# Vector engine's one-hot and selector compares take their column numbers from a PSUM copy in the fused edge loop

A Trainium2 kernel in raw Bass, reviewed for correctness before it was run.

## The reference

~~~python
import numpy as np
import jax
import jax.numpy as jnp
def _softmax(x, axis=-1):
    return jax.nn.softmax(x, axis=axis)
def _gelu(x):
    return jax.nn.gelu(x, approximate=True)
def _silu(x):
    return jax.nn.silu(x)
def _sigmoid(x):
    return jax.nn.sigmoid(x)
def _layernorm(x, axis=-1, eps=1e-05):
    m = jnp.mean(x, axis=axis, keepdims=True)
    v = jnp.var(x, axis=axis, keepdims=True)
    return (x - m) / jnp.sqrt(v + eps)
def _scatter_add(tgt, idx, src, axis=0):
    return tgt.at[idx].add(src)
def _segment_sum(src, seg, n):
    return jax.ops.segment_sum(src, seg, n)
kernel_name = 'mk_gnn_resnorm_d1_gnn_r8_3df9fb'
def setup_inputs(seed: int=0):
    np.random.seed(seed)
    _w = jnp.asarray
    def _rec_inputs():
        import jax
        import jax.numpy as jnp
        _gk = jax.random.key(seed)
        x = -0.0006008 + 1.001 * jax.random.normal(jax.random.fold_in(_gk, 1), (6250, 128), jnp.float32)
        src = jax.random.randint(jax.random.fold_in(_gk, 2), (100000,), 0, 6250, jnp.int32)
        dst = jax.random.randint(jax.random.fold_in(_gk, 3), (100000,), 0, 6250, jnp.int32)
        _o = jnp.argsort(dst, stable=True)
        src = src[_o]
        dst = dst[_o]
        edge_attr_128 = 0.000167468 + 1.0002 * jax.random.normal(jax.random.fold_in(_gk, 11), (100000, 128), jnp.float32)
        return (x, src, dst, edge_attr_128)
    x, src, dst, edge_attr_128 = _rec_inputs()
    def _L0_gnn_setup():
        import jax, jax.numpy as jnp
        import numpy as np
        N_NODES = 2500
        N_EDGES = 40000
        D = 128
        LN_EPS = 1e-05
        key = jax.random.key(seed)
        k1, k2, k3, k4 = jax.random.split(key, 4)
        x = jax.random.normal(k1, (N_NODES, D), dtype=jnp.float32)
        edge_index = jax.random.randint(k2, (2, N_EDGES), 0, N_NODES, dtype=jnp.int64)
        edge_attr = jax.random.normal(k3, (N_EDGES, D), dtype=jnp.float32)
        W = jax.random.normal(k4, (3 * D, D), dtype=jnp.float32) / np.sqrt(3 * D)
        b = jnp.zeros((D,), dtype=jnp.float32)
        gamma = jnp.ones((D,), dtype=jnp.float32)
        beta = jnp.zeros((D,), dtype=jnp.float32)
        return {'x': x, 'edge_index': edge_index, 'edge_attr': edge_attr, 'W': W, 'b': b, 'gamma': gamma, 'beta': beta}
    _L0_gnn_all = _L0_gnn_setup()
    _L0_gnn_in = {k: v for k, v in _L0_gnn_all.items() if k in ('W', 'b', 'gamma', 'beta')}
    del _L0_gnn_all
    return {'x': x, 'src': src, 'dst': dst, 'edge_attr_128': edge_attr_128, 'L0_gnn_W': _L0_gnn_in['W'], 'L0_gnn_b': _L0_gnn_in['b'], 'L0_gnn_gamma': _L0_gnn_in['gamma'], 'L0_gnn_beta': _L0_gnn_in['beta']}
def reference(x, src, dst, edge_attr_128, L0_gnn_W, L0_gnn_b, L0_gnn_gamma, L0_gnn_beta):
    import jax
    import jax.numpy as jnp
    def _L0_gnn_ref(x, edge_index, edge_attr, W, b, gamma, beta):
        import jax, jax.numpy as jnp
        import numpy as np
        N_NODES = 2500
        N_EDGES = 40000
        D = 128
        LN_EPS = 1e-05
        row, col = (edge_index[0], edge_index[1])
        msg_in = jnp.concatenate([x[row], x[col], edge_attr], axis=-1)
        h = msg_in @ W + b
        mu = jnp.mean(h, axis=-1, keepdims=True)
        var = jnp.mean(jnp.square(h - mu), axis=-1, keepdims=True)
        h = (h - mu) * jax.lax.rsqrt(var + LN_EPS) * gamma + beta
        msg = jax.nn.relu(h)
        out = jax.ops.segment_sum(msg, row, num_segments=x.shape[0])
        return out
    edge_index = jnp.stack([src, dst])
    x = _layernorm(x + _L0_gnn_ref(x, edge_index, edge_attr_128, L0_gnn_W, L0_gnn_b, L0_gnn_gamma, L0_gnn_beta), axis=-1)
    return x
_drawn_inputs = setup_inputs
def setup_inputs(seed=0):
    import zlib
    import numpy as np
    out = dict(_drawn_inputs(seed))
    spreads = {'L0_gnn_b': (0.0, 0.1), 'L0_gnn_gamma': (1.0, 0.2), 'L0_gnn_beta': (0.0, 0.1)}
    factors = {}
    for name, (base, spread) in spreads.items():
        noise = np.random.default_rng([zlib.crc32(name.encode()), seed]).standard_normal(out[name].shape)
        drawn = base * np.exp(spread * noise) if base else spread * noise
        out[name] = jnp.asarray(drawn.astype(out[name].dtype))
    for name, factor in factors.items():
        out[name] = (out[name] * factor).astype(out[name].dtype)
    return out
~~~

## The kernel before

This version passed the check below.

Parts that the change does not touch are left out, as marked.

~~~python
import concourse.bass as bass
from concourse import mybir
from contextlib import ExitStack
F32 = mybir.dt.float32
BF16 = mybir.dt.bfloat16
I32 = mybir.dt.int32
ALU = mybir.AluOpType
ACT = mybir.ActivationFunctionType
AX = mybir.AxisListType
P = 128
D = 128
LN_EPS = 1e-5
COLS = 8
GE = P * COLS
HALF = GE // 2
ROW = D + 1
RING = 4
UNIT = 256
UJ = UNIT // P
SJ = 2 * UJ
AHEAD = 3
LEAD = 26
HS_RING = 8
FETCH = 4
FAR = 64
NONE = 600
WN = P // 3
WR = 3 * WN
DU = 7
DV = 8
DC = 16
def bass_gnn_resnorm(nc, x, src, dst, edge, W, b, gamma, beta, out):
    N = x.shape[0]
    E = src.shape[0]
    NB = -(-N // P)
    N_LAST = N - (NB - 1) * P
    NG = -(-E // GE)
    OVER = NG * GE - E
    C = NG * COLS
    BK = NB + 1
    NR = NG + 1
    NQ = -(-NB // 4)
    FUSED = 2 * NG - LEAD
    NLIST = 512
    W_MAX = NB * P - WN
    LEAST = -(-(E - NB * (UNIT - 1)) // UNIT)
    FIRST_FULL = (LEAD - 8) // 2
    IDLE = -(4 * FIRST_FULL - 4 - NB * (UNIT - 1) // UNIT)
    MOST = E // UNIT + IDLE
    PAIRS = 4
    LOOPED = -(-(FUSED + FETCH) // PAIRS) * PAIRS
    TRIP_ADD = NB + 1 - 2 * LOOPED + 2 * (PAIRS - 1)
    TRIP_SHIFT = 3
    MIN_TRIPS = (LEAST + TRIP_ADD) >> TRIP_SHIFT
    MAX_TRIPS = (MOST + TRIP_ADD) >> TRIP_SHIFT
# ... lines 56 to 58 left out
    STEPS = (FUSED + FETCH) // 2
    assert (FUSED + FETCH) % 2 == 0 and FIRST_FULL - 1 + STEPS <= NG and C % DC == 0 and DU * DV >= BK
    tabB = nc.dram_tensor("tabB", (NB * P, 3 * D), BF16)
    near = nc.dram_tensor("near", (NG, GE), BF16)
    rows = nc.dram_tensor("rows", (E + BK * UNIT + 2 * GE, ROW), F32)
# ... lines 64 to 71 left out
    with ctx:
        def sb(name, shape, dt=F32):
            return ctx.enter_context(nc.sbuf_tensor(name, shape, dt))
        def sem(name):
            return ctx.enter_context(nc.semaphore(name))
        def sems(name, n):
            return [sem(f"{name}{i}") for i in range(n)]
        bank = [ctx.enter_context(nc.psum_tensor(f"bank{i}", [P, 512], F32)) for i in range(8)]
# ... lines 80 to 107 left out
        U_MAX = 1.0625
        GAIN_MIN = 1e-30
# ... lines 110 to 137 left out
        SUMS, TABA, HS, PRE = NB * ROW, NB * 3 * D // 2, HS_RING // 2 * SJ * ROW, 2 * SJ * D
# ... lines 139 to 146 left out
        selT_room = room[:, SUMS + TABA + HS + PRE:SUMS + TABA + HS + PRE + 512].bitcast(BF16)
        selT = [selT_room[:, k * SJ * P:(k + 1) * SJ * P] for k in range(2)]
        assert SUMS + TABA + HS + PRE + 512 <= BK * C // 2
        a_left = pre_room[:, 0:512].rearrange("p (t d) -> p t d", t=4)
# ... lines 151 to 166 left out
        ent = small[:, at3:at3 + 8].rearrange("p (v c) -> p v c", v=2)
        assert at3 + 8 <= 2 * NLIST and 4 * NLIST <= HS
        r_row = pre_room[0:1, 512:512 + NLIST]
        too_far = below_end[0:1, 0:4 * STEPS].rearrange("o (k w) -> o k w", w=4)
# ... lines 171 to 176 left out
        B_ROOM = (DU + DV + 3) * C // 2
# ... lines 178 to 182 left out
        DM = DU * DC
# ... lines 184 to 198 left out
        hot_room = turn[:, 2 * HALF + GE:2 * HALF + GE + RING * COLS * BK // 2].bitcast(BF16)
        hot = [hot_room[:, k * COLS * BK:(k + 1) * COLS * BK].rearrange("p (j b) -> p j b", j=COLS) for k in range(RING)]
        src_i = turn[:, 0:C].bitcast(I32)
        near_out = turn[0:NG, 2 * HALF:2 * HALF + HALF].bitcast(BF16)
# ... lines 203 to 208 left out
        xT = late
        sel = [late[:, k * SJ * P:(k + 1) * SJ * P].rearrange("p (j n) -> p j n", j=SJ) for k in range(RING)]
        sel_top = [late[:, k * SJ * P:(k + 1) * SJ * P].bitcast(BF16).rearrange("p (j n h) -> p j n h", j=SJ, h=2)[:, :, :, 1] for k in range(RING)]
        MSG = RING * SJ * P
        msg_room = late[:, MSG:MSG + 2 * SJ * ROW].rearrange("p (k j c) -> p k j c", k=2, j=SJ)
        JUNK = MSG + 2 * SJ * ROW
        junk_room = late[:, JUNK:JUNK + 2 * SJ * D]
        MORE_HS = JUNK + 2 * SJ * D
        hs_high = [late[:, MORE_HS + k * SJ * ROW:MORE_HS + (k + 1) * SJ * ROW].rearrange("p (j c) -> p j c", j=SJ) for k in range(HS_RING // 2)]
        hs = hs_low + hs_high
        assert MORE_HS + HS_RING // 2 * SJ * ROW <= NB * P
        junk = [junk_room[:, k * SJ * D:(k + 1) * SJ * D].rearrange("p (j d) -> p j d", j=SJ) for k in range(2)]
        b_rows = late[:, 0:RING * COLS * 3 * D // 2].bitcast(BF16).rearrange("p (k j c) -> p k j c", k=RING, j=COLS)
        b_part = late[:, 0:RING * COLS * 3 * D // 2].bitcast(BF16).rearrange("p (k j v d) -> p k j v d", k=RING, j=COLS, v=3)
        b_whole = turn[:, 2 * HALF:2 * HALF + HALF].rearrange("p (j d) -> p j d", j=4)
        dst_i = near_bc[:].rearrange("p k e -> p (k e)").bitcast(I32)[:, 0:C]
        dst_idx = sb("dst_idx", [P, RING, COLS], I32)
        ssq = sb("ssq", [P, 2, SJ])
        std = sb("std", [P, 2, SJ])
        rstd = sb("rstd", [P, 2, SJ])
        CH = 7
        NCH = NB // CH
        ACT_CHUNKS = (2, 4)
        STD_LAG = 3
        y = sums[:, :, 0:D]
        y_small = p1[:, NB * D:NB * (D + 11)]
        ystat = y_small[:, 0:NB * 6].rearrange("p (t c) -> p t c", t=NB)
        ymv = y_small[:, NB * 6:NB * 8].rearrange("p (t c) -> p t c", t=NB)
        ystd = y_small[:, NB * 8:NB * 9]
        yrstd = y_small[:, NB * 9:NB * 10]
        yshift = y_small[:, NB * 10:NB * 11]
        B_BANK = (6, 7, 0, 1)
        E_BANK, H_BANK, T_BANK, A_BANK, O_BANK = 1, 2, 4, 5, 7
        ranks_ps = bank[0][:, 0:BK]
        turned = bank[T_BANK][:].bitcast(BF16)[:, 0:SJ * P]
        o_ps = [bank[k][:, 0:2 * ROW].rearrange("p (v c) -> p v c", v=2) for k in (O_BANK, H_BANK)]
        s_iota = sem("iotas_made")
        s_zero = sem("pool_constants_made")
        s_const = sem("dve_constants_made")
        s_idx_in = sem("src_loaded")
        s_dst_in = sem("dst_loaded")
        s_w = sem("weights_loaded")
        s_v = sem("gamma_loaded")
        s_vb = sem("other_vectors_loaded")
        s_x = sems("x_part_loaded", 6)
        s_xl = sem("x_last_loaded")
        s_dve = sem("dve_chain")
        s_wc = sem("weights_centred")
        s_bias = sem("bias_centred")
        s_idx_f = sem("indices_as_float")
        s_idx_t = sem("indices_turned")
# ... lines 260 to 286 left out
        s_lt = sem("units_by_group_turned")
        s_lr = sem("unit_of_each_place_known")
        s_lb = sem("unit_of_each_place_spread")
        s_fill0 = sem("last_pad_filled")
        s_l1 = sem("list_rows_made")
        s_l2 = sem("list_rows_picked")
        s_l3 = sem("list_entries_made")
        s_l4 = sem("list_entries_turned")
        s_list = sem("list_made")
        s_am = sem("a_multiplied")
        s_ahi = sem("a_high_made")
        s_ar = sem("a_rest_made")
        s_amid = sem("a_mid_made")
        s_alo = sem("a_low_made")
        s_ready = sem("summing_rooms_cleared")
        s_turn = sem("pool_turns")
        e_ready = sems("e_loaded", RING)
        e_turned = sem("e_turned")
        eT_ready = sem("eT_copied")
        w_ready = sems("window_loaded", RING)
        n_ready = sems("window_offsets_loaded", RING)
        b_sum = sem("b_parts_added")
        hdt_made = sem("dst_selectors_made")
        hot_made = sem("block_onehot_made")
        h_done = sem("edges_multiplied")
        rank_mm = sem("ranks_summed")
        rank_read = sem("ranks_read")
        rank_sum = sem("ranks_reduced")
        pos_ready = sem("positions_made")
        lo_ready = sem("node_numbers_staged")
        st_ready = sem("rows_staged")
# ... lines 318 to 323 left out
        n_selT = sem("selectors_turned")
        n_selTc = sem("selT_copied")
        n_a = sem("a_rows_selected")
        n_pre = sem("pre_made")
# ... lines 328 to 345 left out
        COUNTED = {4: (0, 17), 5: (17, 33), 6: (33, H2), 8: (H2, H2 + 17), 9: (H2 + 17, H2 + 33), 10: (H2 + 33, NG)}
        A_AT, LIST_AT = 11, 12
        assert A_AT + NQ <= LEAD - 1 and LIST_AT + 10 <= LEAD - FETCH
        U0 = 5
        U1 = (NG - 1) // RING - 1
        def below(n, d, lim):
            return isinstance(n, int) and n + d < lim
        def group_trips(eng, step):
            for g in range(RING * U0):
# ... lines 355 to 384 left out
        HS_TURN = FUSED + FETCH
# ... lines 386 to 397 left out
        def hs_free(s, lag, drained):
            ring = PAIRS if drained else HS_RING
            return None if below(s, lag, ring) else s + (lag - ring + 1)
        def o_at(s, c, lag):
# ... lines 402 to 410 left out
        def entry(eng, regs, table, s, top):
            eng.load(regs, table[0:1, bass.ds(s, 1), :].rearrange("o s v -> o (s v)"))
            return [eng.snap(r, min_val=0, max_val=top) for r in regs]
        def slot(c, lag):
            return (c + lag) % RING
        block = ctx.enter_context(nc.Block())
        @block.sync
        def _(sp):
# ... lines 419 to 426 left out
            def load_edges(g, k):
                last = isinstance(g, int) and g == NG - 1
                sp.dma_start(e_sb[:, k, :].rearrange("p (h e) -> p h e", h=2), edge_last if last else edge_groups[g]).then_inc(e_ready[k], 16)
            load_edges(0, 0)
            for q in range(NQ):
# ... lines 432 to 442 left out
            def fill_pad(bk):
                at = sp.value_load(pad_i[0:1, bk:bk + 1], min_val=0, max_val=E + NB * UNIT)
                sp.dma_start(rows_ap[bass.ds(at, UNIT), :].rearrange("(p j) c -> p (j c)", j=UJ),
                             fill_rows).then_inc(s_fill0 if bk == NB - 1 else s_fill, 16)
            regs = [sp.alloc_register(f"sp_off{v}") for v in range(2)]
            def landed(k, u):
                sp.wait_ge(st_free[k], (u + 1) * 16 * COLS)
            def load_pair(s, c, q, r, drained=False):
# ... lines 451 to 455 left out
                for v in range(2):
                    sp.dma_start(hs[kk][:, v * UJ:(v + 1) * UJ, :],
                                 rows_ap[bass.ds(at[v], UNIT), :].rearrange("(p j) c -> p j c", j=UJ)).then_inc(hs_ready[kk], 16)
            with sp.If_eq(groups_without_window(sp), 0):
                def load_near(g, k):
# ... lines 461 to 472 left out
                def step(g, k, u):
# ... lines 474 to 489 left out
                    for h in range(2):
# ... lines 491 to 494 left out
                        if s + FETCH == 0:
                            sp.wait_ge(s_list, 1)
                            sp.wait_ge(s_fill0, 16)
                            for gg in range(last_group - 3, last_group):
# ... lines 499 to 504 left out
            with sp.Else():
# ... lines 506 to 513 left out
                group_trips(sp, step)
                sp.wait_ge(s_list, 1)
                sp.wait_ge(s_fill0, 16)
                for k in range(RING):
# ... lines 518 to 543 left out
        def _(pool):
# ... lines 545 to 567 left out
            def scatter(g, k):
                pool.wait_ge(pos_ready, g + 1)
                pool.wait_ge(lo_ready, g + 1)
                early = isinstance(g, int) and g == 0
                pool.wait_ge(st_ready, 2 * g + (1 if early else 2))
                settle()
                for j in range(COLS):
# ... lines 575 to 601 left out
            for c in range(NCH):
                yc = y[:, c * CH:(c + 1) * CH, :]
                nc.gpsimd.tensor_tensor(yc, yc, gain[:].unsqueeze(1).to_broadcast([P, CH, D]), ALU.mult).then_inc(f_gain, 1)
        @block.tensor
        def _(pe):
# ... lines 607 to 650 left out
            def count_groups(lo, hi):
                pe.wait_ge(s_hot, 1 if hi <= NG // 2 else 2)
                pe.wait_ge(s_blo, NQ)
                for g in range(lo, hi):
# ... lines 655 to 658 left out
            def sum_counts():
                pe.wait_ge(s_cnt_r, 1)
                pe.matmul(bank[T_BANK][0:NR, 0:BK], upto[0:NR, 0:NR], cnt[:], start=True, stop=True).then_inc(s_cum, 1)
            x_turn(0)
            pe.wait_ge(s_idx_f, 1)
# ... lines 664 to 719 left out
            def turn_units():
                pe.wait_ge(s_l0, 1)
                pe.matmul(bank[T_BANK][0:1, 0:NR], t_now, ident[0:NR, 0:NR], start=True, stop=True).then_inc(s_lt, 1)
            def spread_places():
                pe.wait_ge(s_lr, 1)
# ... lines 725 to 754 left out
            def turn_selectors(s, c):
                pe.wait_ge(n_sel, s + 2)
                if not below(s, 1, 1):
                    pe.wait_ge(n_selTc, s + 1)
                for j in range(SJ):
                    mm = pe.transpose(turned[:, j * P:(j + 1) * P], sel_top[slot(c, 1)][:, j, :], ident_bf[:])
                mm.then_inc(n_selT, 1)
            def select_tile(s, c, at, jj):
                b2 = (c + 1) % 2
                if jj == 0:
                    pe.wait_ge(n_selTc, s + 2)
                    if not below(s, 1, 2):
                        pe.wait_ge(n_pre, s)
# ... lines 768 to 775 left out
            with pe.If_eq(groups_without_window(pe), 0):
# ... lines 777 to 797 left out
                def step(g, k, u):
                    for h in range(2):
                        s, c, q, r = pair_of(g, h)
                        if not below(s, 1, 0):
                            if below(s, 0, 0):
                                pe.wait_ge(s_list, 1)
                                pe.wait_ge(s_alo, NQ)
                            at = entry(pe, regs, blk_i, s + 1, NB - 1)
# ... lines 806 to 847 left out
            with pe.Else():
# ... lines 849 to 876 left out
                def step(s, c, q, r, on):
# ... lines 878 to 881 left out
                    if on(1):
                        turn_selectors(s, c)
                        select_a(s, c, at)
                pe.wait_ge(s_list, 1)
                pair_trips(pe, step)
            pe.wait_ge(st_ready, 2 * NG)
# ... lines 888 to 897 left out
        def _(act):
# ... lines 899 to 950 left out
            def copy_selT(s, c):
                b2 = (c + 1) % 2
                act.wait_ge(n_selT, s + 2)
                if not below(s, 1, 2):
                    act.wait_ge(n_a, s)
                nc.scalar.copy(selT[b2], turned).then_inc(n_selTc, 1)
            def squares(s, c):
                b2 = c % 2
# ... lines 959 to 1034 left out
        def _(dve):
# ... lines 1036 to 1040 left out
            dve.wait_ge(s_iota, 11)
            nc.vector.tensor_scalar(ident[:], iota_row[:], iota_col[:], None, ALU.is_equal).then_inc(s_const, 1)
            nc.vector.tensor_scalar(ident_bf[:], iota_row[:], iota_col[:], None, ALU.is_equal)
            nc.vector.tensor_scalar(minus_bf[:], iota_row[:], iota_col[:], -1.0, ALU.is_equal, ALU.mult)
# ... lines 1045 to 1070 left out
            link(nc.vector.tensor_scalar(w_mean[:], w_mean[:], 1.0 / D, None, ALU.mult))
            link(nc.vector.tensor_tensor(wc[:], w_sb, w_mean[:].unsqueeze(2).to_broadcast([P, 3, D]), ALU.subtract))
            dve.wait_ge(s_v, 16)
            link(nc.vector.tensor_scalar(sgn[:], gb, 0.0, 2.0, ALU.is_ge, ALU.mult))
            link(nc.vector.tensor_scalar(sgn[:], sgn[:], -1.0, None, ALU.add))
            nc.vector.tensor_tensor(wc[:], wc[:], sgn[:].unsqueeze(1).to_broadcast([P, 3, D]), ALU.mult).then_inc(s_wc, 1)
            x_copy(0)
            dve.wait_ge(s_idx_in, 48)
# ... lines 1079 to 1121 left out
            link(nc.vector.tensor_tensor(diagonal, bank[2][0:DM, 0:DV * DC].rearrange("p (v c) -> p v c", v=DV),
                                         same_col.unsqueeze(1).to_broadcast([DM, DV, DC]), ALU.mult))
            link(nc.vector.tensor_reduce(col_counts, diagonal, AX.X, ALU.add))
            nc.vector.tensor_tensor(spread, u_step.unsqueeze(2).to_broadcast([DM, DU, DV]),
                                    col_counts.unsqueeze(1).to_broadcast([DM, DU, DV]), ALU.mult).then_inc(s_spread, 1)
            x_copy(10)
            for h in range(2):
                a = nc.vector.tensor_scalar(near_out[:, h * HALF:(h + 1) * HALF].rearrange("g (j p) -> g p j", j=4),
                                            idx_f[:, 1, h * HALF:(h + 1) * HALF].rearrange("g (p j) -> g p j", j=4),
                                            w_low[:, h:h + 1], None, ALU.subtract)
                x_copy(11 + h)
            a.then_inc(s_near, 1)
            link(nc.vector.memset(dup[:], 0.0))
            repeats(0, 14)
            dve.wait_ge(s_tot, 1)
            link(nc.vector.tensor_scalar(room_of[:], bank[3][:, 0:BK], float(UNIT), None, ALU.add))
            link(nc.vector.tensor_tensor_scan(end_at[:], room_of[:], room_of[:], 0.0, ALU.add, ALU.bypass))
            nc.vector.tensor_tensor(start[:], end_at[:], room_of[:], ALU.subtract).then_inc(s_base, 1)
            nc.vector.tensor_scalar(pad_i[:], end_at[0:1, :], float(-UNIT), None, ALU.add).then_inc(s_pads, 1)
            dve.wait_ge(s_wbc, 1)
            link(nc.vector.tensor_copy(w_i[:], bank[2][0:1, 128:2 * NG + 129]))
            nc.vector.tensor_tensor(w_i[0:1, 2 * NG:2 * NG + 1], w_i[0:1, 2 * NG:2 * NG + 1], bank[2][0:1, 2 * NG + 129:2 * NG + 130], ALU.add).then_inc(s_wi, 1)
            def block_onehot(g, k):
                if not below(g, 0, RING):
                    dve.wait_ge(rank_mm, g - 2)
                nc.vector.tensor_tensor(hot[k], iota_blk[:].unsqueeze(1).to_broadcast([P, COLS, BK]),
                                        hi_bf[:, bass.ds(g * COLS, COLS)].unsqueeze(2).to_broadcast([P, COLS, BK]),
                                        ALU.is_equal).then_inc(hot_made, 1)
            block_onehot(0, 0)
            block_onehot(1, 1)
            dve.wait_ge(s_vb, 32)
            link(nc.vector.tensor_reduce(b_mean[:], vecs[:, 0, :], AX.X, ALU.add))
            link(nc.vector.tensor_scalar(b_mean[:], b_mean[:], 1.0 / D, None, ALU.mult))
            nc.vector.scalar_tensor_tensor(bc[:], vecs[:, 0, :], b_mean[:], sgn[:], ALU.subtract, ALU.mult).then_inc(s_bias, 1)
            def final_vectors():
                link(nc.vector.tensor_tensor(gain[:], gb, sgn[:], ALU.mult))
                link(nc.vector.tensor_scalar(floor[:], gain[:], GAIN_MIN, None, ALU.max))
                link(nc.vector.reciprocal(floor[:], floor[:]))
                link(nc.vector.scalar_tensor_tensor(floor[:], beta_bc, -(float(D) ** -0.5), floor[:], ALU.mult, ALU.mult))
                link(nc.vector.tensor_scalar(floor[:], floor[:], -U_MAX, U_MAX, ALU.max, ALU.min))
                link(nc.vector.tensor_scalar(gain[:], gain[:], float(D) ** 0.5, None, ALU.mult))
                nc.vector.scalar_tensor_tensor(lift[:], gain[:], -U_MAX, beta_bc, ALU.mult, ALU.max)
            def count_onehot(h, lo, hi):
                half = slice(h * C // 2, (h + 1) * C // 2)
                for bk in range(lo, hi):
# ... lines 1167 to 1173 left out
            def list_rows():
                dve.wait_ge(s_cum, 1)
                link(nc.vector.tensor_copy(cum[:], bank[T_BANK][0:NR, 0:BK]))
                nc.vector.tensor_copy(fl_i[:, 0, :], cum[:])
                link(nc.vector.tensor_tensor(fl_i[:, 1, :], cum[:], cnt[:], ALU.subtract))
# ... lines 1179 to 1188 left out
            def list_places():
                by_four = iota_list[0:1, 0:4 * STEPS].rearrange("o (k w) -> o k w", w=4)
                dve.wait_ge(s_lt, 1)
                nc.vector.memset(behind[:, 0:1], 0.0)
                link(nc.vector.scalar_tensor_tensor(missing, bank[T_BANK][0:1, FIRST_FULL - 1:FIRST_FULL - 1 + STEPS], -4.0,
                                                    by_four[:, :, 0], ALU.add, ALU.subtract))
                link(nc.vector.tensor_tensor_scan(behind[:, 1:STEPS + 1], missing, missing, 0.0, ALU.min, ALU.bypass))
                nc.vector.scalar_tensor_tensor(done_by, behind[:, 1:STEPS + 1], 4.0, by_four[:, :, 0], ALU.add, ALU.add)
                units = r_row[:, 0:4 * STEPS].rearrange("o (k w) -> o k w", w=4)
                link(nc.vector.tensor_tensor(units, by_four, behind[:, 0:STEPS].unsqueeze(2).to_broadcast([1, STEPS, 4]), ALU.add))
                link(nc.vector.tensor_tensor(too_far, units, done_by.unsqueeze(2).to_broadcast([1, STEPS, 4]), ALU.is_ge))
                nc.vector.scalar_tensor_tensor(units, too_far, float(NONE), units, ALU.mult, ALU.add)
                nc.vector.tensor_scalar(r_row[:, 4 * STEPS:NLIST], iota_list[0:1, 4 * STEPS:NLIST], behind[:, STEPS:STEPS + 1], None,
# ... lines 1202 to 1209 left out
            def list_groups():
                dve.wait_ge(s_lb, 1)
                nc.vector.tensor_copy(r_ent[:], bank[O_BANK][:, 0:4])
                link(nc.vector.tensor_scalar(below_end, bank[T_BANK][0:NR, 0:NLIST], t_now, None, ALU.is_lt))
                nc.vector.scalar_tensor_tensor(chosen, bank[T_BANK][0:NR, 0:NLIST], t_old, below_end, ALU.is_ge, ALU.mult).then_inc(s_l1, 1)
            def list_entries():
                nc.vector.tensor_scalar(pad_at[:], end_at[:], float(-UNIT), None, ALU.add)
                nc.vector.memset(reached[:, :, NB:BK], 0.0)
                dve.wait_ge(s_l2, 1)
                picked = bank[T_BANK][:, 0:8 * NB].rearrange("p (c v b) -> p c v b", c=4, v=2)
                link(nc.vector.tensor_tensor(reached[:, :, 0:NB], picked[:, :, 0, :], r_ent[:].unsqueeze(2).to_broadcast([P, 4, NB]), ALU.is_le))
                link(nc.vector.tensor_reduce(ent[:, 0, :], reached[:, :, 0:NB], AX.X, ALU.add))
                nc.vector.tensor_scalar(ent[:, 0, :], ent[:, 0, :], -1.0, None, ALU.add)
# ... lines 1223 to 1227 left out
            def list_tables():
                dve.wait_ge(s_l4, 1)
                nc.vector.tensor_copy(blk_i, bank[T_BANK][0:1, :].rearrange("o (s v) -> o s v", v=2))
                nc.vector.tensor_copy(off_i, bank[O_BANK][0:1, :].rearrange("o (s v) -> o s v", v=2)).then_inc(s_list, 1)
            def clear_sums():
                nc.vector.memset(sums, 0.0).then_inc(s_ready, 1)
# ... lines 1234 to 1248 left out
            def rank_products(g, k):
                dve.wait_ge(rank_mm, g + 1)
                if not below(g, 0, 1):
                    dve.wait_ge(rank_sum, g)
                nc.vector.tensor_tensor(prod[:], hot[k], ranks_ps.unsqueeze(1).to_broadcast([P, COLS, BK]), ALU.mult).then_inc(rank_read, 1)
            def rank_sums(g):
                dve.wait_ge(rank_read, g + 1)
# ... lines 1256 to 1264 left out
            def add_run(s, c, at, v, drained=False):
                if v == 0:
                    dve.wait_ge(n_o, s - 2)
                if not (v == 0 and below(s, -3, 1)):
                    dve.wait_ge(n_run, 2 * (s - 3) + v)
                yb = sums[:, bass.ds(at[v], 1), :].squeeze(1)
                nc.vector.tensor_tensor(yb, yb, o_ps[o_at(s, c, -3) if drained else 0][:, v, :], ALU.add).then_inc(n_run, 1)
            def add_pair(s, c, q, r):
                b2, kk = c % 2, hs_at(s, c, q, r, 0)[0]
                dve.wait_ge(n_a, s + 1)
                if not below(s, 0, 2):
                    dve.wait_ge(n_ssq, s - 1)
                    dve.wait_ge(n_msg, s - 1)
                nc.vector.tensor_tensor(pre[b2], bank[A_BANK + b2][:].rearrange("p (j d) -> p j d", j=SJ),
                                        hs[kk][:, :, 0:D], ALU.add).then_inc(n_pre, 1)
            def root_inverse(s, c):
                b2 = (c - 1) % 2
                dve.wait_ge(n_std, s)
                if not below(s, -1, 2):
                    dve.wait_ge(n_msg, s - 2)
                nc.vector.reciprocal(rstd[:, b2, :], std[:, b2, :]).then_inc(n_rs, 1)
            def messages(s, c):
                b2 = (c - 1) % 2
                dve.wait_ge(n_rs, s)
                if not below(s, -1, 2):
                    dve.wait_ge(n_o, s - 2)
                for j in range(SJ):
                    a = nc.vector.scalar_tensor_tensor(msg_room[:, b2, j, 0:D], pre[b2][:, j, :], rstd[:, b2, j:j + 1],
                                                       floor[:], ALU.mult, ALU.max)
                a.then_inc(n_msg, 1)
            def selectors(s, c, q, r):
                kk, hk = slot(c, 2), hs_at(s, c, q, r, 2)
                dve.wait_ge(hs_ready[hk[0]], hk[1] * 32)
                if not below(s, 2, RING):
                    dve.wait_ge(n_o, s + 3 - RING)
                nc.vector.tensor_tensor(sel[kk], iota_row[:].unsqueeze(1).to_broadcast([P, SJ, P]),
                                        hs[hk[0]][:, :, D].unsqueeze(2).to_broadcast([P, SJ, P]), ALU.is_equal).then_inc(n_sel, 1)
            after_setup = chain[0]
            dve.wait_ge(s_wi, 1)
            with dve.If_eq(groups_without_window(dve), 0):
                def dst_selectors(g, k, u):
                    dve.wait_ge(n_ready[k], u * 16 + 16)
                    if not below(g, 0, 2):
                        dve.wait_ge(h_done, 2 * g - 2)
                    nc.vector.tensor_scalar(hot_dT[k % 2], near_bc[:, k, :], third[:], None, ALU.is_equal).then_inc(hdt_made, 1)
                rank_products(0, 0)
                rank_sums(0)
                positions(0, 0, 0)
                dst_selectors(0, 0, 0)
                def step(g, k, u):
                    last = isinstance(g, int) and g == NG - 1
                    k1, u1 = slot(k, 1), u + (k + 1) // RING
                    for h in range(2):
                        s, c, q, r = pair_of(g, h)
                        if not below(s, -3, 0):
                            at = entry(dve, regs, blk_i, s - 3, NB - 1)
                            add_run(s, c, at, 0)
                        if not below(s, -1, 0):
                            root_inverse(s, c)
                        if not below(s, -3, 0):
                            add_run(s, c, at, 1)
                        if not below(s, -1, 0):
                            messages(s, c)
                        if h == 1 and not last:
                            rank_products(g + 1, k1)
                        if not below(s, 0, 0):
                            add_pair(s, c, q, r)
                        if h == 0:
                            if not last:
                                dst_selectors(g + 1, k1, u1)
                            if g + 2 < NG:
                                block_onehot(g + 2, slot(k, 2))
                        elif not last:
                            rank_sums(g + 1)
                        if not below(s, 2, 0):
                            selectors(s, c, q, r)
                        if h == 1 and not last:
                            positions(g + 1, k1, u1)
                        t = 2 * g + h
                        if A_AT < t <= A_AT + NQ:
                            a_low(t - A_AT - 1)
                        if A_AT <= t < A_AT + NQ:
                            a_rest(t - A_AT)
                        if t == A_AT + NQ:
                            dve.wait_ge(s_list, 1)
                            number_messages()
                    if g < 4:
                        count_onehot(g // 2, g % 2 * BK // 2, BK // 2 if g % 2 == 0 else BK)
                    if g == 4:
                        repeats(14, NG)
                    if 2 * g == LIST_AT + 10:
                        final_vectors()
                    if 2 * g == LIST_AT - 2:
                        read_counts()
                        clear_sums()
                    if 2 * g == LIST_AT:
                        list_rows()
                    if 2 * g == LIST_AT + 2:
                        list_places()
                    if 2 * g == LIST_AT + 4:
                        list_groups()
                    if 2 * g == LIST_AT + 6:
                        list_entries()
                    if 2 * g == LIST_AT + 8:
                        list_tables()
                every_group(step)
            with dve.Else():
                chain_fused, chain[0] = chain[0], after_setup
                dve.wait_ge(dst_t, 1)
                for q in range(4):
                    dve.wait_ge(s_tab[q], 16 * (NQ // 4 + (q < NQ % 4)))
                for h in range(2):
                    o = dst_i.rearrange("p (g j) -> p j g", j=COLS)[:, 4 * h:4 * h + 4, :]
                    a = nc.vector.tensor_copy(o, bank[2 + h][:, 0:4 * NG].rearrange("p (j g) -> p j g", j=4))
                a.then_inc(s_col, 1)
                dve.wait_ge(s_col, 2)
                def dst_numbers(g, k):
                    nc.vector.tensor_copy(dst_idx[:, k, :], dst_i[:, bass.ds(g * COLS, COLS)]).then_inc(dsti_ready, 1)
                dst_numbers(0, 0)
                dst_numbers(1, 1)
                repeats(14, NG)
# ... lines 1386 to 1391 left out
                list_groups()
                list_entries()
                list_tables()
                clear_sums()
                dve.wait_ge(s_list, 1)
                for q in range(NQ):
                    a_rest(q)
                    a_low(q)
                rank_products(0, 0)
                rank_sums(0)
                positions(0, 0, 0)
                def step(g, k, u):
                    last = isinstance(g, int) and g == NG - 1
                    k1, u1 = slot(k, 1), u + (k + 1) // RING
                    if not (isinstance(g, int) and g + 2 >= NG):
                        block_onehot(g + 2, slot(k, 2))
                    if not last:
                        rank_products(g + 1, k1)
                        rank_sums(g + 1)
                        positions(g + 1, k1, u1)
                    if not (isinstance(g, int) and g + 2 >= NG):
                        kk = (k + 2) % RING
                        if not below(g, 2, RING):
                            dve.wait_ge(b_ready[kk], (u + (k + 2) // RING) * 16 * COLS)
                        dst_numbers(g + 2, kk)
                    dve.wait_ge(b_ready[k], (u + 1) * 16 * COLS)
                    for h in range(2):
                        dve.wait_ge(h_done, 2 * g + h + 1)
                        parts = b_part[:, k, 4 * h:4 * h + 4, :, :]
                        if not (h == 0 and below(g, 0, 1)):
                            dve.wait_ge(st_ready, 2 * g + h)
                        nc.vector.tensor_tensor(b_whole, parts[:, :, 1, :], parts[:, :, 2, :], ALU.add).then_inc(b_sum, 1)
# ... lines 1424 to 1432 left out
                    dve.wait_ge(st_free[k], 16 * COLS * ((NG - 1 - k) // RING + 1))
                number_messages()
                def step(s, c, q, r, on):
                    if on(-3):
                        at = entry(dve, regs, blk_i, s - 3, NB - 1)
                        add_run(s, c, at, 0)
                    if on(-1):
                        root_inverse(s, c)
                    if on(-3):
                        add_run(s, c, at, 1)
                    if on(-1):
                        messages(s, c)
                    if on(0):
                        add_pair(s, c, q, r)
                    if on(2):
                        selectors(s, c, q, r)
                pair_trips(dve, step)
            def step(s, c, q, r, on):
                if on(-3):
                    at = entry(dve, regs, blk_i, s - 3, NB - 1)
                if on(0):
                    add_pair(s, c, q, r)
                if on(-3):
                    add_run(s, c, at, 0, True)
                if on(-1):
                    root_inverse(s, c)
                if on(-3):
                    add_run(s, c, at, 1, True)
                if on(-1):
                    messages(s, c)
                if on(2):
                    selectors(s, c, q, r)
            drain_trips(dve, trip_count(dve), step)
            for c in range(NCH + 1):
                if c < NCH:
                    yc, y2c = y[:, c * CH:(c + 1) * CH, :], y2[:, c * CH:(c + 1) * CH, :]
                    dve.wait_ge(f_eb, c + 1)
                    nc.vector.tensor_tensor(y2c, y2c, x_in[:, c * CH:(c + 1) * CH, :], ALU.add).then_inc(f_lift, 1)
                    dve.wait_ge(f_lift, c + 1)
                    dve.wait_ge(f_gain, c + 1)
                    nc.vector.tensor_tensor(yc, yc, y2c, ALU.add).then_inc(f_add, 1)
                    dve.wait_ge(f_add, c + 1)
                    for t in range(c * CH, (c + 1) * CH):
                        a = nc.vector.bn_stats(ystat[:, t, :], y[:, t, :])
                    a.then_inc(f_st, 1)
                    dve.wait_ge(f_st, c + 1)
                    for t in range(c * CH, (c + 1) * CH):
# ... lines 1480 to 1492 left out
_INS = ['x', 'src', 'dst', 'edge_attr_128', 'L0_gnn_W', 'L0_gnn_b', 'L0_gnn_gamma', 'L0_gnn_beta']
_OUTS = [((6250, 128), 'float32')]
def kernel(**inputs):
# ... lines 1496 to 1501 left out
    for name in _INS:
        a = _np.ascontiguousarray(inputs[name])
        arrays[f"in_{name}_dram"] = a
        args.append(nc.dram_tensor(f"in_{name}_dram", a.shape, _mybir.dt.from_np(a.dtype), kind="ExternalInput").ap())
    for i, (shape, dtype) in enumerate(_OUTS):
        dt = _mybir.dt.from_np(_np.dtype(dtype))
        args.append(nc.dram_tensor(f"out_{i}_dram", shape, dt, kind="ExternalOutput").ap())
# ... lines 1509 to 1513 left out
~~~

## The change

`selectors` and `block_onehot` compare two SBUF operands, so the Vector engine reads its second input through the interface it shares with GpSimd, which is scattering rows at the same time. The change copies `iota_row` once into spare columns of the T bank. The fused loop's compares then read their numbers from PSUM and only one input from SBUF. A wait on `n_selTc` places these reads between the copy-out of one selector turn and the start of the next. The other paths keep the SBUF numbers.

~~~diff
--- before.py
+++ after.py
@@ -240,8 +240,9 @@
         B_BANK = (6, 7, 0, 1)
         E_BANK, H_BANK, T_BANK, A_BANK, O_BANK = 1, 2, 4, 5, 7
         ranks_ps = bank[0][:, 0:BK]
         turned = bank[T_BANK][:].bitcast(BF16)[:, 0:SJ * P]
+        iota_ps = bank[T_BANK][:, 256:256 + P]
         o_ps = [bank[k][:, 0:2 * ROW].rearrange("p (v c) -> p v c", v=2) for k in (O_BANK, H_BANK)]
         s_iota = sem("iotas_made")
         s_zero = sem("pool_constants_made")
         s_const = sem("dve_constants_made")
@@ -298,8 +299,9 @@
         s_ar = sem("a_rest_made")
         s_amid = sem("a_mid_made")
         s_alo = sem("a_low_made")
         s_ready = sem("summing_rooms_cleared")
+        s_iota_ps = sem("iota_in_psum")
         s_turn = sem("pool_turns")
         e_ready = sems("e_loaded", RING)
         e_turned = sem("e_turned")
         eT_ready = sem("eT_copied")
@@ -1140,16 +1142,16 @@
             nc.vector.tensor_scalar(pad_i[:], end_at[0:1, :], float(-UNIT), None, ALU.add).then_inc(s_pads, 1)
             dve.wait_ge(s_wbc, 1)
             link(nc.vector.tensor_copy(w_i[:], bank[2][0:1, 128:2 * NG + 129]))
             nc.vector.tensor_tensor(w_i[0:1, 2 * NG:2 * NG + 1], w_i[0:1, 2 * NG:2 * NG + 1], bank[2][0:1, 2 * NG + 129:2 * NG + 130], ALU.add).then_inc(s_wi, 1)
-            def block_onehot(g, k):
+            def block_onehot(g, k, numbers):
                 if not below(g, 0, RING):
                     dve.wait_ge(rank_mm, g - 2)
-                nc.vector.tensor_tensor(hot[k], iota_blk[:].unsqueeze(1).to_broadcast([P, COLS, BK]),
+                nc.vector.tensor_tensor(hot[k], numbers.unsqueeze(1).to_broadcast([P, COLS, BK]),
                                         hi_bf[:, bass.ds(g * COLS, COLS)].unsqueeze(2).to_broadcast([P, COLS, BK]),
                                         ALU.is_equal).then_inc(hot_made, 1)
-            block_onehot(0, 0)
-            block_onehot(1, 1)
+            block_onehot(0, 0, iota_blk[:])
+            block_onehot(1, 1, iota_blk[:])
             dve.wait_ge(s_vb, 32)
             link(nc.vector.tensor_reduce(b_mean[:], vecs[:, 0, :], AX.X, ALU.add))
             link(nc.vector.tensor_scalar(b_mean[:], b_mean[:], 1.0 / D, None, ALU.mult))
             nc.vector.scalar_tensor_tensor(bc[:], vecs[:, 0, :], b_mean[:], sgn[:], ALU.subtract, ALU.mult).then_inc(s_bias, 1)
@@ -1291,14 +1293,14 @@
                 for j in range(SJ):
                     a = nc.vector.scalar_tensor_tensor(msg_room[:, b2, j, 0:D], pre[b2][:, j, :], rstd[:, b2, j:j + 1],
                                                        floor[:], ALU.mult, ALU.max)
                 a.then_inc(n_msg, 1)
-            def selectors(s, c, q, r):
+            def selectors(s, c, q, r, numbers):
                 kk, hk = slot(c, 2), hs_at(s, c, q, r, 2)
                 dve.wait_ge(hs_ready[hk[0]], hk[1] * 32)
                 if not below(s, 2, RING):
                     dve.wait_ge(n_o, s + 3 - RING)
-                nc.vector.tensor_tensor(sel[kk], iota_row[:].unsqueeze(1).to_broadcast([P, SJ, P]),
+                nc.vector.tensor_tensor(sel[kk], numbers.unsqueeze(1).to_broadcast([P, SJ, P]),
                                         hs[hk[0]][:, :, D].unsqueeze(2).to_broadcast([P, SJ, P]), ALU.is_equal).then_inc(n_sel, 1)
             after_setup = chain[0]
             dve.wait_ge(s_wi, 1)
             with dve.If_eq(groups_without_window(dve), 0):
@@ -1331,14 +1333,16 @@
                             add_pair(s, c, q, r)
                         if h == 0:
                             if not last:
                                 dst_selectors(g + 1, k1, u1)
-                            if g + 2 < NG:
-                                block_onehot(g + 2, slot(k, 2))
                         elif not last:
                             rank_sums(g + 1)
+                        if not below(s, 1, 0):
+                            dve.wait_ge(n_selTc, s + 2)
+                        if h == 0 and g + 2 < NG:
+                            block_onehot(g + 2, slot(k, 2), iota_ps[:, 0:BK] if 2 * g > LIST_AT + 8 else iota_blk[:])
                         if not below(s, 2, 0):
-                            selectors(s, c, q, r)
+                            selectors(s, c, q, r, iota_ps)
                         if h == 1 and not last:
                             positions(g + 1, k1, u1)
                         t = 2 * g + h
                         if A_AT < t <= A_AT + NQ:
@@ -1366,8 +1370,11 @@
                     if 2 * g == LIST_AT + 6:
                         list_entries()
                     if 2 * g == LIST_AT + 8:
                         list_tables()
+                        dve.wait_ge(s_list, 1)
+                        nc.vector.tensor_copy(iota_ps, iota_row[:]).then_inc(s_iota_ps, 1)
+                        dve.wait_ge(s_iota_ps, 1)
                 every_group(step)
             with dve.Else():
                 chain_fused, chain[0] = chain[0], after_setup
                 dve.wait_ge(dst_t, 1)
@@ -1403,9 +1410,9 @@
                 def step(g, k, u):
                     last = isinstance(g, int) and g == NG - 1
                     k1, u1 = slot(k, 1), u + (k + 1) // RING
                     if not (isinstance(g, int) and g + 2 >= NG):
-                        block_onehot(g + 2, slot(k, 2))
+                        block_onehot(g + 2, slot(k, 2), iota_blk[:])
                     if not last:
                         rank_products(g + 1, k1)
                         rank_sums(g + 1)
                         positions(g + 1, k1, u1)
@@ -1444,9 +1451,9 @@
                         messages(s, c)
                     if on(0):
                         add_pair(s, c, q, r)
                     if on(2):
-                        selectors(s, c, q, r)
+                        selectors(s, c, q, r, iota_row[:])
                 pair_trips(dve, step)
             def step(s, c, q, r, on):
                 if on(-3):
                     at = entry(dve, regs, blk_i, s - 3, NB - 1)
@@ -1460,9 +1467,9 @@
                     add_run(s, c, at, 1, True)
                 if on(-1):
                     messages(s, c)
                 if on(2):
-                    selectors(s, c, q, r)
+                    selectors(s, c, q, r, iota_row[:])
             drain_trips(dve, trip_count(dve), step)
             for c in range(NCH + 1):
                 if c < NCH:
                     yc, y2c = y[:, c * CH:(c + 1) * CH, :], y2[:, c * CH:(c + 1) * CH, :]
~~~

## The check

The check is the build for the chip, then a run in the instruction-level simulator with its race detector on. The run must end, and the outputs must be finite and agree with the reference within bounds. The ways it can end:

A. it passes
B. a data race: two accesses to the same memory (SBUF, PSUM or DRAM) that nothing orders, a PSUM bank conflict among them
C. a semaphore race: a wait that different increments can meet, or an increment or clear that is not ordered with a wait and can change what the wait sees
D. deadlock or hang: instructions wait on each other for ever, whether the build finds the cycle, the simulator stops, or the run times out
E. NaN or inf turns up in an output or on the way
F. wrong values: finite, but they differ from the reference by more than the check allows
G. a read of memory that was never written or still holds another tile's data, or an access out of bounds
H. the build refuses the kernel: no space, an operand or instruction that the hardware rules do not allow, or a check of the builder such as low-precision accumulation
I. the chip stops the program with an error

## The review, before the run

**Placement.** `turned` is 512 bf16 columns, so it fills fp32 columns 0–255 of bank 4. `iota_ps` is columns 256–383, so the bytes are disjoint. A later transpose clears written-bits over the bank but leaves data in place, as the Trainium skill's PSUM page says. The fp32 Vector write is legal, and each compare has exactly one PSUM tensor input. `rank_products` already mixes a broadcast fp32 PSUM operand with bf16 SBUF, so the operand form has a precedent.

**First write.** The T bank carries list work until `list_tables`, which waits for `s_l4`. The copy runs at the end of g = 10, after `dve.wait_ge(s_list, 1)`, so both table reads are complete. `dve.wait_ge(s_iota_ps, 1)` closes the same-engine read-after-write. The first reader is `block_onehot(13, …)` at g = 11, because `2 * g > LIST_AT + 8` means g ≥ 11. The first `selectors` call is at s = -2, t = 24. No unwritten read is possible.

**Bank 4 conflicts, the main risk.** PE writes `turned`, ACT reads it, and DVE now reads the same bank. Disjoint columns do not help, because the skill's PSUM page counts any two engines on one bank and quadrant, reads included.
- At step s, `dve.wait_ge(n_selTc, s + 2)` means pairs 0..s+1 are turned and copied out.
- The next turn, pair s+2, belongs to `turn_selectors(s + 1)`. It waits for `n_sel` ≥ s+3, which only `selectors(s)` supplies.
- `block_onehot` now sits after the wait and before `selectors`, so it is inside the same window.
- At t = 22–24 the wait is skipped. The first turn needs `n_sel` ≥ 1, from `selectors(-2)` at t = 24, so bank 4 is quiet.
- After the last fused step, s = 169, `n_sel` is 172, and the drain's first turn (pair 171) needs 172. The drain reads `iota_row`.
- The A products run at t = 11–23 beside list work in banks 4 and 7, ranks in 0, edges in 1 and H from 2. Banks 5 and 6 are the natural place for them.

**Deadlock, the least trusted place.** DVE now waits within step s for ACT's `copy_selT(s)`, which waits for PE's `turn_selectors(s)`, and parts of both engines' order are not shown.
- That turn needs `n_sel` ≥ s+2, from the previous DVE step.
- Work delayed behind the wait is `n_sel` s+3, `hot_made` g+3 and `positions(g+1)`.
- Ranks for g+1 need `hot_made` g+2 and `rank_read` g+1, both made at DVE step g-1. Ranks for g+2 also need `rank_read` g+2, so PE cannot place them before this step's first turn.
- If the output sum precedes the turn, the ring wait `n_o >= s - 1` points to pair s-2. That needs `n_msg` s-1 and `n_run` 2(s-2), and `add_run` in this step supplies the latter before the wait.
- `squares(s)` needs `add_pair(s)`, also before the wait, as are `dst_selectors` and `rank_products`.
- At s = -1 PE also waits for `s_alo` ≥ 13. The last `a_low` is issued at t = 24, one step earlier.

A cycle would need the output sum to run at lag -1, which the ring waits make implausible.

**Semaphores.** `s_iota_ps` has one increment and one wait, in one branch. `n_selTc` is incremented only by ACT, once per pair, and the new waits are monotone. At s = 169 the wait is 171, matching pairs 0..170.

**Signatures and trip values.** Every visible call of both functions passes `numbers`. The fused step already tests `g + 2 < NG` and `2 * g == LIST_AT` as Python integers, so the new selection is resolved at build time.

**Values.** `iota_row` builds the identity against `iota_col`, so it holds 0..127 and the copy is exact. `iota_ps[:, 0:BK]` gives 0..49, which matches `iota_blk` if that is a plain block count. Its construction is not shown, leaving a small wrong-value risk.

Chances: A 86, B 5, C 1, D 4, E 0.5, F 1.5, G 0.5, H 1, I 0.5.

Forecast: A

## The result

The version passed the check. It also gave the right result on a Trainium2 chip.

## An earlier try

An earlier version of this change failed with a data race:

~~~text
RaceCondition: Single-core race (core 0)
WRITE(bank4) without proper synchronization with prior op READ(bank4) which is DVE instruction #333, but this WRITE is only synchronized with DVE instructions through #331.
Prior Instruction I-39215 : DVE TensorCopy wait:S[list_entries_turned]>=1 out=[dt.int32@pair_i_set:[[1024, 1], [4, 256], [1, 2]]] in=[dt.float32@bank4_set:[[512, 1], [1, 512]]] 
Current Instruction I-39217 : DVE TensorCopy out=[dt.float32@bank4_set+256:[[512, 128], [1, 128]]] in=[dt.float32@iota_row_set:[[128, 128], [1, 128]]]  update:S[iota_in_psum]++1
~~~

From that version to this one:

~~~diff
--- before.py
+++ after.py
@@ -1365,18 +1365,19 @@
                         list_rows()
                     if 2 * g == LIST_AT + 2:
                         list_places()
                     if 2 * g == LIST_AT + 4:
                         list_groups()
                     if 2 * g == LIST_AT + 6:
                         list_entries()
                     if 2 * g == LIST_AT + 8:
                         list_tables()
+                        dve.wait_ge(s_list, 1)
                         nc.vector.tensor_copy(iota_ps, iota_row[:]).then_inc(s_iota_ps, 1)
                         dve.wait_ge(s_iota_ps, 1)
                 every_group(step)
             with dve.Else():
                 chain_fused, chain[0] = chain[0], after_setup
                 dve.wait_ge(dst_t, 1)
                 for q in range(4):
                     dve.wait_ge(s_tab[q], 16 * (NQ // 4 + (q < NQ % 4)))
                 for h in range(2):
~~~

## Why

**The first write into the spare columns.** The earlier try settles this place. `list_tables` copies `blk_i` from `bank[T_BANK][0:1, :]`, which the message prints as `[[512, 1], [1, 512]]`: one partition, all 512 columns. The new copy writes `bank4_set+256`, 128 columns on 128 partitions. The two overlap on partition 0 in columns 256–383, so the copy is a write after a read of the same bytes.

Both instructions are on the Vector engine in program order, and the detector still refused the pair: the write was "only synchronized with DVE instructions through #331" and the read was #333.

The added `dve.wait_ge(s_list, 1)` waits for the increment on the `off_i` copy, which stands after the `blk_i` copy and before the wait. Holder precedes waiter on one engine, so the wait cannot block itself. This line is the only difference between the two versions, and the later one passed.

**The first reads.** `dve.wait_ge(s_iota_ps, 1)` follows the copy. The copy runs at g = 10, where `2 * g == LIST_AT + 8`. Reads start at g = 11, because the choice is `2 * g > LIST_AT + 8`. The Trainium skill's page "VectorE: DVE Perf Modes" says that a Vector instruction's pipeline flush does not make a same-engine read after a write safe, so the wait gives the order explicitly. The operation of `dst_selectors` also lies between the copy and the first read, so whether the wait alone decides is not known; leaving it out was not run.

**Bank 4 shared by three engines.** `turned` takes fp32 columns 0–255 and `iota_ps` columns 256–383, so no bytes clash. The skill's page "PSUM — Partial Sum Buffer" counts any two engines in one bank and quadrant at the same time as a collision, reads included, so order is still needed.
- In step s, from s = -1 on, `dve.wait_ge(n_selTc, s + 2)` passes only after `copy_selT(s)` has finished reading `turned`. The reads before that precede the first turn, which needs the `n_sel` count that `selectors(-2)` supplies.
- The next transposes, `turn_selectors(s + 1)`, wait for `n_sel` ≥ s + 3. Only `selectors(s)` supplies that count, and it stands after the wait.
- `block_onehot` was moved to lie between the two, so its read shares the window.

Waiting for `s + 1`, or leaving `block_onehot` at its old place before the wait, could let a compare read while the turn of pair s + 1 is still being written or copied, as far as the waits shown go. Neither was run.

**Deadlock.** The new wait makes the Vector engine depend on `copy_selT(s)` and `turn_selectors(s)`. The latter needs `n_sel` ≥ s + 2, which the previous Vector step supplied. `add_run`, `rank_products`, `dst_selectors` and `add_pair` stand before the wait and are not held by it. The run ended, which confirms that the rest of the PE and ACT order holds no cycle on these inputs.

**Values.** The copy is fp32 to fp32, and each compare has only one PSUM tensor input. The passing outputs agree with `iota_ps[:, 0:BK]` standing in for `iota_blk`.

**Not settled.** The earlier message names an instruction that exists only in the fused branch, so that branch runs. Nothing shows the other branch running. It keeps its SBUF operands. No timing is shown, so the gain is open.

## On a chip

The simulator pass rests on semaphore order. The skill's page "PSUM — Partial Sum Buffer" says that a bank collision on the chip raises an error and mostly corrupts reads, at times without the error near the edge of the overlap. This version gave the right result on a Trainium2 chip; nothing shown gives other timings or a run of the unfused branch.

## The review in hindsight

The forecast was right. Two steps decided it: "The copy runs at the end of g = 10, after `dve.wait_ge(s_list, 1)`, so both table reads are complete", and the count that places every read of `iota_ps` from s = -1 on between `copy_selT(s)` and `turn_selectors(s + 1)`. The earlier try shows that the first step names the very line the version depends on.

One thing was left thin there. The review compared `iota_ps` with `turned` and called the bytes disjoint, but did not say that the `blk_i` copy reads all 512 columns of partition 0 and so overlaps columns 256–383. That overlap is the hazard the wait closes, and `bank[T_BANK][0:1, :]` in `list_tables` shows it.

The deadlock paragraph ends on "implausible" for a PE order that could not be read in full. The run closed that point, and the 4 per cent given to it was a fair allowance.

## What to carry to other kernels

When a constant is parked in the spare columns of a scratch bank, compare its columns with every other use of that bank, earlier or later, not only with the use it will live beside. Here the race detector refused a write after a read with no wait between them, although both were on one engine. For reads in a bank that other engines keep using, find the wait that ends the previous access and the increment that permits the next, and keep every read between them.
